# A change to a kernel

A Trainium2 kernel in Tile for eight cores. Each change is traced through the code before it is run; then its result is given, and at the end why.

## The inputs

From the reference program:

~~~python
kernel_name = 'mk_seq_postln_d1_jaxref_r8_d94f27'
~~~

The reference program's inputs, by name, type and shape, before any split over the cores:

~~~text
L0_attn_hidden_states: bfloat16 [1, 1024, 512]
L0_attn_in_proj_w: bfloat16 [18560, 512]
L0_attn_conv_w: bfloat16 [10240, 1, 4]
L0_attn_conv_b: bfloat16 [10240]
L0_attn_dt_bias: bfloat16 [128]
L0_attn_A_log: bfloat16 [128]
L0_attn_D: bfloat16 [128]
L0_attn_norm_w: bfloat16 [8192]
L0_attn_out_proj_w: bfloat16 [512, 8192]
L0_ffn_weight: bfloat16 [512, 512]
L0_ffn_bias: bfloat16 [512]
~~~

## The kernel

This version passes the check below. Parts that the changes do not touch are left out, as marked.

~~~python
import numpy as np
import concourse.bass as bass
import concourse.tile as tile
from concourse import mybir
BF = mybir.dt.bfloat16
F32 = mybir.dt.float32
I32 = mybir.dt.int32
ACT = mybir.ActivationFunctionType
OP = mybir.AluOpType
AX = mybir.AxisListType
ENG = mybir.EngineType
GROUPS = [list(range(8))]
ALL8 = ("core_a", "core_b", "hbm")
L = 1024
H = 512
NCH = 8
Q = 128
BLK = 256
NBLK = 4
HC = 16
HD = 64
CH = HC * HD
NX = 8
MAGIC = 1.5 * 2.0 ** 22
TIE = 2e-6
def input_shard_spec():
    return {
        "L0_attn_dt_bias": (ALL8,),
        "L0_attn_A_log": (ALL8,),
        "L0_attn_D": (ALL8,),
        "L0_attn_norm_w": (ALL8,),
        "L0_attn_out_proj_w": (None, ALL8),
        "L0_ffn_weight": (ALL8, None),
    }
def kernel(tc, ins, outs):
    nc = tc.nc
    pe, act, dve, pool, sp = nc.tensor, nc.scalar, nc.vector, nc.gpsimd, nc.sync
    hid = ins["L0_attn_hidden_states"]
    w_in = ins["L0_attn_in_proj_w"]
    conv_w = ins["L0_attn_conv_w"]
    conv_b = ins["L0_attn_conv_b"]
    out = outs[0]
    neg_scr = nc.dram_tensor("neg_scr", (128, 3, Q), BF)
    pos_scr = nc.dram_tensor("pos_scr", (128, 3, Q), BF)
    import contextlib
    with contextlib.ExitStack() as ex:
        cpool = ex.enter_context(tc.sbuf_pool(name="const", bufs=1))
        big = ex.enter_context(tc.sbuf_pool(name="big", bufs=1))
        work = ex.enter_context(tc.sbuf_pool(name="work", bufs=2))
        psa = ex.enter_context(tc.psum_pool(name="psa", bufs=4))
        psd = ex.enter_context(tc.psum_pool(name="psd", bufs=2))
        pss = ex.enter_context(tc.psum_pool(name="pss", bufs=2))
        ex.enter_context(tc.manual_schedule())
        onesb = cpool.tile([128, 512], BF, name="onesb")
        dve.memset(onesb[:], 1.0)
        hT = big.tile([128, 4, L], BF, name="hT")
        wbcT = big.tile([128, 4, 272], BF, name="wbcT")
        wxT = big.tile([128, 4, CH], BF, name="wxT")
        wgT = big.tile([128, 4, CH], BF, name="wgT")
        woT = big.tile([128, NX, H], BF, name="woT")
        wrow = cpool.tile([128, 2, H], BF, name="wrow")
        dtrow = cpool.tile([16, H], BF, name="dtrow")
        sp.dma_start_transpose(out=hT[:, :, 0:256], in_=hid[0, 0:256, :])
        pida = act.partition_id()
        act.dma_start(out=wrow[:], in_=w_in[16384:18432, :].rearrange("(g r p) f -> r p g f", g=2, r=8)
                      [bass.ds(pida, 1)].rearrange("o p g f -> (o p) g f"))
        act.dma_start(out=dtrow[:], in_=w_in[bass.ds(pida * 16 + 18432, 16), :])
        sp.dma_start_transpose(out=hT[:, :, 256:512], in_=hid[0, 256:512, :])
        sp.dma_start_transpose(out=hT[:, :, 512:1024], in_=hid[0, 512:1024, :])
        pid = sp.partition_id()
        for i in range(2):
            sp.dma_start_transpose(out=wxT[:, :, i * 512:(i + 1) * 512],
                                   in_=w_in[bass.ds(pid * 1024 + 8192 + i * 512, 512), :])
        for i in range(2):
            sp.dma_start_transpose(out=wgT[:, :, i * 512:(i + 1) * 512],
                                   in_=w_in[bass.ds(pid * 1024 + i * 512, 512), :])
        cwrow = cpool.tile([10, 128, 4], BF, name="cwrow")
        cbrow = cpool.tile([2, 128], BF, name="cbrow")
        nwrow = cpool.tile([8, 128], BF, name="nwrow")
        cb2 = cpool.tile([128, 512], BF, name="cb2")
        dve.memset(cb2[:], 0.0)
        hvec = cpool.tile([128, 3, HC], BF, name="hvec")
        cwf = conv_w[:, 0, :]
        act.dma_start(out=cwrow[0:2], in_=cwf[8192:10240, :].rearrange("(g r p) k -> r g p k", g=2, r=8)
                      [bass.ds(pida, 1)].rearrange("o g p k -> (o g) p k"))
        act.dma_start(out=cwrow[2:10], in_=cwf[bass.ds(pida * 1024, 1024), :].rearrange("(i p) k -> i p k", i=8))
        act.dma_start(out=cbrow[:], in_=conv_b[8192:10240].rearrange("(g r p) -> r g p", g=2, r=8)
                      [bass.ds(pida, 1)].rearrange("o g p -> (o g) p"))
        act.dma_start(out=hvec[:, 0, :], in_=ins["L0_attn_dt_bias"][:].partition_broadcast(128))
        act.dma_start(out=hvec[:, 1, :], in_=ins["L0_attn_A_log"][:].partition_broadcast(128))
        cbv = conv_b[bass.ds(pid * 1024, 1024)].rearrange("(i q d) -> q i d", q=2, d=64)
        for q in range(2):
            sp.dma_start(out=cb2[64 * q:64 * q + 1, :].rearrange("o (i d) -> o i d", d=64), in_=cbv[q:q + 1])
        sp.dma_start(out=hvec[:, 2, :], in_=ins["L0_attn_D"][:].partition_broadcast(128))
        sp.dma_start_transpose(out=woT[:], in_=ins["L0_attn_out_proj_w"][:, :])
# ... lines 96 to 103 stand in the diff
        for i in range(9):
            pe.matmul(warm[:], lhsT=onesb[:, 0:128], rhs=onesb[:], start=True, stop=True)
        ident = cpool.tile([128, 128], BF, name="ident")
        identf = cpool.tile([128, 128], F32, name="identf")
        id64 = cpool.tile([128, 64], BF, name="id64")
        triu = cpool.tile([128, 128], F32, name="triu")
        ntriu = cpool.tile([128, 128], F32, name="ntriu")
        tril1 = cpool.tile([128, 128], F32, name="tril1")
        ones = cpool.tile([128, 128], F32, name="ones")
        xbc = big.tile([128, 2, 3 + L], BF, name="xbc")
        xpre = big.tile([128, NX, 3 + L], BF, name="xpre")
        dl = cpool.tile([115, 2, NCH, Q], BF, name="dl")
        dr = [cpool.tile([115, 2, HC, 64], BF, name=f"dr{i}") for i in range(2)]
        dve.memset(ones[:], 1.0)
        pool.affine_select(out=ident[:], in_=onesb[:, 0:128], compare_op=OP.is_equal, fill=0.0, base=0,
                           pattern=[[-1, 128]], channel_multiplier=1)
        pool.affine_select(out=triu[:], in_=ones[:], compare_op=OP.is_ge, fill=0.0, base=0,
                           pattern=[[1, 128]], channel_multiplier=-1)
        pool.affine_select(out=tril1[:], in_=ones[:], compare_op=OP.is_gt, fill=0.0, base=0,
                           pattern=[[-1, 128]], channel_multiplier=1)
        dve.memset(xbc[:, :, 0:3], 0.0)
        dve.memset(xpre[:, :, 0:3], 0.0)
        dve.memset(dr[0][0:112, 0], 0.0)
        dve.tensor_tensor(id64[:], ident[:, 0:64], ident[:, 64:128], op=OP.add)
        dve.tensor_copy(identf[:], ident[:])
        dve.tensor_scalar(ntriu[:], triu[:], -1.0, None, op0=OP.mult)
        dve.tensor_copy(dl[64:115].rearrange("p a c j -> p (a c) j"),
                        onesb[64:115, 0:128].unsqueeze(1).broadcast_to((51, 2 * NCH, Q)))
        for k in range(2):
            pool.affine_select(out=dl[0:64, k], in_=onesb[0:64, 0:128].unsqueeze(1).broadcast_to((64, NCH, Q)),
                               compare_op=OP.is_ge, fill=0.0,
                               base=-(1 + 64 * k), pattern=[[0, NCH], [1, Q]], channel_multiplier=-1)
        pool.affine_select(out=dr[0][0:64, 0], in_=dr[0][0:64, 0], compare_op=OP.not_equal, fill=-1e30, base=0,
                           pattern=[[0, HC], [1, 64]], channel_multiplier=-1)
        for k in range(3):
            pool.affine_select(out=dr[0][64:112, 0], in_=dr[0][64:112, 0], compare_op=OP.not_equal, fill=1.0,
                               base=16 * k, pattern=[[1, HC], [0, 64]], channel_multiplier=-1)
        pcw = cpool.tile([128, 4, 10], F32, name="pcw")
        pcb = cpool.tile([128, 2], F32, name="pcb")
        pnw = cpool.tile([128, 8], F32, name="pnw")
        diagb = big.tile([128, 2, 4, 128], BF, name="diagb")
        diagx = big.tile([128, NX, 4, 64], BF, name="diagx")
        def make_diagx(i, eng):
            for k in range(4):
                eng.tensor_scalar(diagx[:, i, k, :], id64[:], pcw[:, k, 2 + i:3 + i], None, op0=OP.mult)
        bcT = big.tile([128, 2, L], BF, name="bcT")
        def proj_bc(b):
            ps = psa.tile([128, 2, BLK], F32, name="pre", tag="a")
            for u in range(2):
                for k in range(4):
                    pe.matmul(ps[:, u, :], lhsT=wbcT[:, k, u * 128:u * 128 + 128], rhs=hT[:, k, b * BLK:b * BLK + BLK],
                              start=(k == 0), stop=(k == 3))
            dve.tensor_copy(xbc[:, :, 3 + b * BLK:3 + b * BLK + BLK], ps[:])
        def conv_bc(u, hf):
            t0 = hf * 512
            ps = psa.tile([128, 512], F32, name="cbc", tag="a")
            for k in range(4):
                pe.matmul(ps[:], lhsT=diagb[:, u, k, :], rhs=xbc[:, u, t0 + k:t0 + k + 512],
                          start=(k == 0), stop=(k == 3))
            act.activation(bcT[:, u, t0:t0 + 512], ps[:], ACT.Silu, bias=pcb[:, u:u + 1])
        def params_T():
            pp = pss.tile([128, 4, 10], BF, name="pp", tag="s")
            for k in range(4):
                pe.transpose(pp[:, k, :], cwrow[:, :, k], ident[0:10, 0:10])
            dve.tensor_copy(pcw[:], pp[:])
            for i in range(2):
                for k in range(4):
                    dve.tensor_scalar(diagb[:, i, k, :], ident[:], pcw[:, k, i:i + 1], None, op0=OP.mult)
            pb_ = pss.tile([128, 2], BF, name="ppb", tag="s")
            pe.transpose(pb_[:], cbrow[:], ident[0:2, 0:2])
            dve.tensor_copy(pcb[:], pb_[:])
        for u in range(2):
            pw = psa.tile([128, 4, 128], BF, name="pw", tag="a")
            for k in range(4):
                pe.transpose(pw[:, k, :], wrow[:, u, k * 128:k * 128 + 128], ident[:])
            if u == 0:
                dve.tensor_copy(wbcT[:, :, 0:128], pw[:])
            else:
                act.activation(wbcT[:, :, 128:256], pw[:], ACT.Copy)
        pw = pss.tile([128, 4, 16], BF, name="pwd", tag="s")
        for k in range(4):
            pe.transpose(pw[:, k, :], dtrow[:, k * 128:k * 128 + 128], ident[0:16, 0:16])
        act.activation(wbcT[:, :, 256:272], pw[:], ACT.Copy)
# ... lines 187 to 194 left out
        for c in range(NCH):
            for k in range(4):
                pe.matmul(dtp[:, c, :], lhsT=hT[:, k, c * Q:(c + 1) * Q], rhs=wbcT[:, k, 256:272],
                          start=(k == 0), stop=(k == 3))
        dtv = cpool.tile([128, NCH, HC], F32, name="dtv")
        dve.tensor_tensor(dtv[:], dtp[:], hvec[:, 0, :].unsqueeze(1).broadcast_to((128, NCH, HC)), op=OP.add)
# ... lines 201 to 205 left out
        dve.tensor_scalar(ldt[:], dt[:], 2.0 ** -100, 2.0 ** 40, op0=OP.max, op1=OP.mult)
        act.activation(ldt[:], ldt[:], ACT.Ln)
        adt = cpool.tile([128, NCH, HC], F32, name="adt")
        dve.scalar_tensor_tensor(adt[:], dt[:], -1.0, aexp[:].unsqueeze(1).broadcast_to((128, NCH, HC)),
                                 op0=OP.mult, op1=OP.mult)
# ... lines 211 to 213 left out
        for hf in range(2):
            for u in range(2):
                conv_bc(u, hf)
        spl = cpool.tile([128, 2, 3, Q], BF, name="spl")
        edec = cpool.tile([128, 3, NCH, HC], F32, name="edec")
        ecum, etot = edec[:, 0], edec[:, 2]
        xsc = cpool.tile([128, NCH, HC], F32, name="xsc")
        def load_cum(c):
            for k in range(2):
                sp.dma_start(out=dr[c % 2][112:115, k],
                             in_=pos_scr[c * 16:c * 16 + 16, :, k * 64:k * 64 + 64].rearrange("h s i -> s h i"))
        def decays():
            cpt = psd.tile([128, 2, 128], F32, name="cpt", tag="d")
            pe.matmul(cpt[:, 0, :], lhsT=adt2, rhs=ntriu[:], start=True, stop=False)
            pe.matmul(cpt[:, 0, :], lhsT=ldt[:].rearrange("p c h -> p (c h)"), rhs=identf[:], start=False, stop=True)
            pe.matmul(cpt[:, 1, :], lhsT=adt2, rhs=triu[:], start=True, stop=True)
            cps = psd.tile([128, 3, 128], F32, name="cps", tag="d")
            pe.matmul(cps[:, 0, :], lhsT=triu[:], rhs=adt2, start=True, stop=True)
            pe.matmul(cps[:, 1, :], lhsT=tril1[:], rhs=adt2, start=True, stop=True)
            pe.matmul(cps[:, 2, :], lhsT=ones[:], rhs=adt2, start=True, stop=True)
            r1 = cpool.tile([128, 2, Q], F32, name="r1")
            r2 = cpool.tile([128, 2, Q], F32, name="r2")
            dve.tensor_scalar(r1[:, 0, :], cpt[:, 0, :], -40.0 * float(np.log(2.0)), None, op0=OP.add)
            dve.tensor_copy(r1[:, 1, :], cpt[:, 1, :])
            dve.tensor_copy(spl[:, :, 0, :], r1[:])
            dve.tensor_tensor(r2[:], r1[:], spl[:, :, 0, :], op=OP.subtract)
            dve.tensor_copy(spl[:, :, 1, :], r2[:])
            dve.tensor_tensor(r2[:], r2[:], spl[:, :, 1, :], op=OP.subtract)
            dve.tensor_copy(spl[:, :, 2, :], r2[:])
            sp.dma_start(out=neg_scr[:, :, :], in_=spl[:, 0])
            sp.dma_start(out=pos_scr[:, :, :], in_=spl[:, 1])
            for k in range(2):
                for s in range(3):
                    sp.dma_start(out=dl[64 + s * 16:80 + s * 16, k, :, :],
                                 in_=neg_scr[:, s, :].rearrange("(c h) j -> h c j", h=HC))
                if k == 0:
                    load_cum(0)
            load_cum(1)
            dve.tensor_copy(dr[0][0:112, 1], dr[0][0:112, 0])
            dve.tensor_copy(dr[1][0:112, 0], dr[0][0:112, 0])
            dve.tensor_copy(dr[1][0:112, 1], dr[0][0:112, 0])
            return cps
        def edecays(cps):
            act.activation(edec[:].rearrange("p a c h -> p a (c h)"), cps[:], ACT.Exp)
            dve.tensor_tensor(xsc[:], dt[:], edec[:, 1], op=OP.mult)
        xtok = [None] * NCH
        sgate = [None] * NCH
        def a_proj(b):
            t0 = b * BLK
            for g in range(4):
                ps = psa.tile([128, 2, BLK], F32, name="pre", tag="a")
                for u in range(2):
                    i = 2 * g + u
                    for k in range(4):
                        pe.matmul(ps[:, u, :], lhsT=wxT[:, k, i * 128:(i + 1) * 128], rhs=hT[:, k, t0:t0 + BLK],
                                  start=(k == 0), stop=(k == 3))
                dve.tensor_copy(xpre[:, 2 * g:2 * g + 2, 3 + t0:3 + t0 + BLK], ps[:])
                yield 2048
        def a_conv(c):
            xtok[c] = work.tile([128, CH], BF, name="xtok", bufs=4)
            xv = xtok[c][:].rearrange("p (i q d) -> p q i d", q=2, d=64)
            ps = [psa.tile([128, NX, 64], F32, name=f"cx{q}", tag="a") for q in range(2)]
            for q in range(2):
                r = slice(64 * q, 64 * q + 64)
                pe.matmul(ps[q][:], lhsT=onesb[r, 0:128], rhs=cb2[r, :], start=True, stop=False)
            for i in range(NX):
                if i == 4:
                    yield 1300
                for k in range(4):
                    for q in range(2):
                        r = slice(64 * q, 64 * q + 64)
                        pe.matmul(ps[q][:, i, :], lhsT=xpre[r, i, c * Q + k:c * Q + k + Q], rhs=diagx[r, i, k, :],
                                  start=False, stop=(k == 3 and i == NX - 1))
            for q in range(2):
                act.activation(xv[:, q], ps[q][:], ACT.Silu)
            if c > 1:
                make_xd(c)
                make_dx(c)
            yield 2600
        def a_gate(c):
            sgate[c] = work.tile([128, CH], BF, name="sgate", bufs=4)
            for hf in range(2):
                ps = psa.tile([128, 512], F32, name="gt", tag="a")
                for k in range(4):
                    pe.matmul(ps[:], lhsT=hT[:, k, c * Q:c * Q + Q], rhs=wgT[:, k, hf * 512:hf * 512 + 512],
                              start=(k == 0), stop=(k == 3))
                act.activation(sgate[c][:, hf * 512:hf * 512 + 512], ps[:], ACT.Silu)
                yield 2048
        def a_second(b):
            yield from a_conv(2 * b)
            yield from a_conv(2 * b + 1)
            yield from a_gate(2 * b)
# ... lines 306 to 313 stand in the diff
        mt = [None] * NCH
        xdt = [None] * NCH
        dxt = [None] * NCH
        yt = [None] * NCH
        rstd = [None] * NCH
        def heads(ap):
            return ap.rearrange("p (h d) -> p h d", d=HD)
        def bc(v):
            return v.unsqueeze(2).broadcast_to((v.shape[0], v.shape[1], HD))
        def g_and_btok(hf):
            ps = pss.tile([128, 4, Q], F32, name="gp", tag="s")
            pb = pss.tile([128, 4, Q], BF, name="bt", tag="s")
            for u in range(4):
                c = 4 * hf + u
                ts_ = slice(c * Q, c * Q + Q)
                pe.matmul(ps[:, u, :], lhsT=bcT[:, 0, ts_], rhs=bcT[:, 1, ts_], start=True, stop=True)
                pe.transpose(pb[:, u, :], bcT[:, 0, ts_], ident[:])
            dve.tensor_copy(gmask[:, 4 * hf:4 * hf + 4, :], ps[:])
            dve.tensor_copy(btok[:, 4 * hf:4 * hf + 4, :], pb[:])
        def diffs(c):
            le = work.tile([128, HC, Q], BF, name="lexp", bufs=3)
            expd[c] = le
            d = dr[c % 2]
            for k in range(2):
                for hh in range(2):
                    ps = psd.tile([128, 8, 64], F32, name="dif", tag="d")
                    pe.matmul(ps[:], lhsT=dl[:, k, c, :], rhs=d[:, k, hh * 8:hh * 8 + 8, :], start=True, stop=True)
                    act.activation(le[:, hh * 8:hh * 8 + 8, k * 64:k * 64 + 64], ps[:], ACT.Exp)
                    yield 512
            if c + 2 < NCH:
                load_cum(c + 2)
        def make_m(c):
            mt[c] = work.tile([128, HC, Q], BF, name="m")
            dve.tensor_tensor(mt[c][:], expd[c][:], gmask[:, c, :].unsqueeze(1).broadcast_to((128, HC, Q)), op=OP.mult)
        def make_xd(c):
            if c < NCH - 1:
                xdt[c] = work.tile([128, CH], BF, name="xd")
                pool.tensor_tensor(heads(xdt[c][:]), heads(xtok[c][:]), bc(xsc[:, c, :]), op=OP.mult)
        def make_dx(c):
            dxt[c] = work.tile([128, CH], BF, name="dx")
            pool.tensor_tensor(heads(dxt[c][:]), heads(xtok[c][:]), bc(hvec[:, 2, :]), op=OP.mult)
        yps = [None] * NCH
        parts = [None] * NCH
        def transp(c):
            yp = psa.tile([128, NX, 128], BF, name="yp", tag="a")
            for i in range(NX):
                pe.transpose(yp[:, i, :], yt[c][:, i * 128:i * 128 + 128], ident[:])
            yT = work.tile([128, NX, 128], BF, name="yT")
            act.activation(yT[:], yp[:], ACT.Copy)
            yps[c] = yT
        def outproj(c):
            op = psa.tile([128, H], F32, name="op", tag="a")
            for i in range(NX):
                pe.matmul(op[:], lhsT=yps[c][:, i, :], rhs=woT[:, i, :], start=(i == 0), stop=(i == NX - 1))
            parts[c] = work.tile([128, H], F32, name="part", bufs=4)
            if c < NCH - 1:
                act.activation(parts[c][:], op[:], ACT.Copy, scale=rstd[c][:])
            else:
# ... lines 372 to 433 stand in the diff
        def weave(g1, g2, n):
            g1, g2 = iter(g1), iter(g2)
            live = True
            while live:
                live = False
                for _ in range(n):
                    if next(g1, None) is not None:
                        live = True
                        yield 1
# ... lines 443 to 454 stand in the diff
            e = pl.tile(shape, I32, name=nm + "e")
            m = pl.tile(shape, F32, name=nm + "m")
            dve.tensor_scalar(e[:], v.bitcast(I32), 0x7F800000, None, op0=OP.bitwise_and)
            dve.tensor_scalar(m[:], e[:].bitcast(F32), 1.0, MAGIC, op0=OP.max, op1=OP.mult)
            t = pl.tile(shape, F32, name=nm + "t")
            dve.tensor_tensor(t[:], v, m[:], op=OP.add)
            dve.tensor_tensor(t[:], t[:], m[:], op=OP.subtract)
            return t
        mhalf = cpool.tile([128, 1], F32, name="mhalf")
        pool.memset(mhalf[:], -0.5)
        def rsqrt(v, scale, nm, pl):
            n = v.shape[0]
            a = pl.tile([n, 1], F32, name=nm + "a")
            r = pl.tile([n, 1], F32, name=nm + "r")
            pool.tensor_scalar(a[:], v, scale, 1e-5, op0=OP.mult, op1=OP.add)
            pool.tensor_tensor(r[:], a[:], mhalf[0:n, :], op=OP.pow)
            return r
        wqT_own = cpool.tile([128, 4, 64], BF, name="wqT_own")
        wqt = cpool.tile([128, 2, 128], BF, name="wqt")
        wqT = cpool.tile([128, 4, 8, 64], BF, name="wqT")
        def prep_ffn_weight():
            wamax = cpool.tile([128, 2], F32, name="wamax")
            dve.tensor_reduce(wamax[:], wq_in[:], AX.X, OP.max, apply_absolute_value=True)
            wscale = cpool.tile([128, 2], F32, name="wscale")
            dve.tensor_scalar(wscale[:], wamax[:], 1.0 / 6.0, None, op0=OP.mult)
            winv = cpool.tile([128, 2], F32, name="winv")
            dve.reciprocal(winv[:], wscale[:])
            wv = cpool.tile([128, 2, 128], F32, name="wv")
            for g in range(2):
                dve.tensor_scalar(wv[:, g, :], wq_in[:, g, :], winv[:, g:g + 1], TIE, op0=OP.mult, op1=OP.subtract)
            wg = to_grid(wv[:], [128, 2, 128], "wg", cpool)
            for g in range(2):
                dve.tensor_scalar(wqt[:, g, :], wg[:, g, :], wscale[:, g:g + 1], None, op0=OP.mult)
        def pass_ffn_weight():
            wqp = psa.tile([128, 2, 128], BF, name="wqp", tag="a")
            for g in range(2):
                pe.transpose(wqp[:, g, :], wqt[:, g, :], ident[:])
            for g in range(2):
                dve.tensor_copy(wqT_own[:].rearrange("p (u g) o -> p g u o", g=2)[:, g],
                                wqp[:, g, :].rearrange("p (o u) -> p u o", u=2))
            gather_ffn_weight()
        def gather_ffn_weight():
            with tc.collective(replica_groups=GROUPS, shared_outs=[wqT[:]], sems=1) as cc:
                inc = cc.remote_dma_broadcast_einops(wqT[:], wqT_own[:], remote_sem=cc.sems[0],
                                                     repeat="R p k o -> S p k R o")
                cc.wait_inc(cc.sems[0], inc, acquire=[wqT[:]])
        def fold_norm():
            pn = psa.tile([128, 8], BF, name="ppn", tag="a")
            pe.transpose(pn[:], nwrow[:], ident[0:8, 0:8])
# ... lines 504 to 509 stand in the diff
        run(a_conv(1))
        for hf in range(2):
            g_and_btok(hf)
        run(a_gate(0))
        edecays(cps)
        make_xd(0)
        make_dx(0)
        fold_norm()
        prep_ffn_weight()
        run(weave((v for g in (diffs(0), diffs(1)) for v in g), a_proj(1), 2))
# ... lines 520 to 526 stand in the diff
                ds = ([diffs(c + 1)] if c > 0 else []) + [diffs(c + 2)] + ([diffs(c + 3)] if c == 4 else [])
                fill = weave((v for g in ds for v in g), a_proj(b) if c > 0 else iter(()), 2)
            elif b < NBLK:
# ... lines 530 to 632 stand in the diff
~~~

## The check

Each version is built for the chip and then run in the instruction-level simulator with its race detector on. The run must end, and the outputs must be finite and agree with the reference within bounds. A version can fail by a data race, a semaphore race, a deadlock, NaN or inf, wrong values, a read of memory that it has not written, or a refusal by the build. The simulator fills memory that was never written with NaN and refuses most reads of bytes that still belong to an earlier tile. Tile gives a tile its slot at its first write; tiles of one tag take their slots in the order in which the code first writes them, while other ready work may be reordered; a deadlock over slots is found when the kernel is built.

## Change 1, to the kernel above

~~~diff
--- before.py
+++ after.py
@@ -96,8 +96,8 @@
         sp.dma_start(out=nwrow[:], in_=ins["L0_attn_norm_w"][:].rearrange("(i p) -> i p", i=8))
         wq_in = cpool.tile([128, 2, 128], BF, name="wq_in")
         fbias = cpool.tile([128, H], BF, name="fbias")
-        hown = cpool.tile([96, H], BF, name="hown")
-        hown6 = cpool.tile([16, H], BF, name="hown6")
+        hown = cpool.tile([64, H], BF, name="hown")
+        hown2 = cpool.tile([48, H], BF, name="hown2")
         h8 = cpool.tile([128, H], BF, name="h8")
         sp.dma_start(out=wq_in[:], in_=ins["L0_ffn_weight"][:, :].rearrange("o (u g i) -> (o u) g i", u=2, g=2))
         warm = psd.tile([128, 512], F32, name="warm", tag="d")
@@ -306,8 +306,8 @@
             yield from a_gate(2 * b + 1)
         S = big.tile([128, CH], F32, name="S")
         Sb = [big.tile([128, CH], BF, name=f"Sb{i}") for i in range(2)]
-        xattn = cpool.tile([96, H], F32, name="xattn")
-        xlast = cpool.tile([32, H], F32, name="xlast")
+        xattn = cpool.tile([64, H], F32, name="xattn")
+        xlast = cpool.tile([64, H], F32, name="xlast")
         gmask = cpool.tile([128, NCH, Q], BF, name="gmask")
         btok = cpool.tile([128, NCH, Q], BF, name="btok")
         expd = [None] * NCH
@@ -372,62 +372,106 @@
                 dve.scalar_tensor_tensor(parts[c][:], op[:], rstd[c][:], h8[:], op0=OP.mult, op1=OP.add)
         def exchange(c):
             part = parts[c]
-            dst = xattn[16 * c:16 * c + 16, :] if c < 6 else xlast[16 * c - 96:16 * c - 80, :]
+            dst = xattn[16 * c:16 * c + 16, :] if c < 4 else xlast[16 * c - 64:16 * c - 48, :]
             with tc.collective(replica_groups=GROUPS, shared_outs=[dst], shared_ins=[part[:]], sems=1) as cc:
                 inc = cc.remote_dma_broadcast_einops(dst, part[:], remote_sem=cc.sems[0],
                                                      reduce="R (S t) f -> S t f", op=OP.add)
                 cc.wait_inc(cc.sems[0], inc, acquire=[dst], acquire_for_writing=[part[:]])
-        def slot(c):
-            ts_ = slice(c * Q, c * Q + Q)
-            if c < NCH - 1:
-                for hf in range(2):
-                    hs = slice(hf * 512, hf * 512 + 512)
-                    st = pss.tile([128, 512], F32, name="st", tag="s")
-                    pe.matmul(st[:], lhsT=btok[:, c, :], rhs=xdt[c][:, hs], start=True, stop=True)
-                    if c > 0:
-                        dve.tensor_tensor(S[:, hs], S[:, hs], st[:], op=OP.add)
-                    else:
-                        dve.tensor_copy(S[:, hs], st[:])
-                act.activation(Sb[c % 2][:], S[:], ACT.Copy)
-                if c + 1 < NCH - 1:
-                    pool.tensor_tensor(heads(S[:]), heads(S[:]), bc(etot[:, c + 1, :]), op=OP.mult)
-                yield
-            t1 = dxt[c]
-            if c > 0:
-                t1 = work.tile([128, CH], BF, name="t1")
-                for hf in range(2):
-                    hs = slice(hf * 512, hf * 512 + 512)
-                    yo = pss.tile([128, 512], F32, name="yo", tag="s")
-                    pe.matmul(yo[:], lhsT=bcT[:, 1, ts_], rhs=Sb[(c - 1) % 2][:, hs], start=True, stop=True)
-                    dve.tensor_tensor(heads(t1[:, hs]), heads(yo[:]), bc(ecum[:, c, hf * 8:hf * 8 + 8]), op=OP.mult)
-                yield
-                if c < NCH - 1:
-                    transp(c - 1)
-                    yield
-                dve.tensor_tensor(t1[:], t1[:], dxt[c][:], op=OP.add)
-            y = work.tile([128, CH], BF, name="y")
-            yt[c] = y
-            ss = work.tile([128, 2], F32, name="ss")
-            sq = work.tile([128, 512], BF, name="sq")
+        def state(c):
             for hf in range(2):
                 hs = slice(hf * 512, hf * 512 + 512)
-                yd = pss.tile([128, 512], F32, name="yd", tag="s")
-                for h in range(8):
-                    hh = hf * 8 + h
-                    pe.matmul(yd[:, h * 64:h * 64 + 64], lhsT=mt[c][:, hh, :], rhs=xtok[c][:, hh * 64:hh * 64 + 64],
-                              start=True, stop=True)
+                st = pss.tile([128, 512], F32, name="st", tag="s")
+                pe.matmul(st[:], lhsT=btok[:, c, :], rhs=xdt[c][:, hs], start=True, stop=True)
+                if c > 0:
+                    dve.tensor_tensor(S[:, hs], S[:, hs], st[:], op=OP.add)
+                else:
+                    dve.tensor_copy(S[:, hs], st[:])
+            act.activation(Sb[c % 2][:], S[:], ACT.Copy)
+            if c + 1 < NCH - 1:
+                pool.tensor_tensor(heads(S[:]), heads(S[:]), bc(etot[:, c + 1, :]), op=OP.mult)
+        def y_off(c):
+            t1 = work.tile([128, CH], BF, name="t1")
+            for hf in range(2):
+                hs = slice(hf * 512, hf * 512 + 512)
+                yo = pss.tile([128, 512], F32, name="yo", tag="s")
+                pe.matmul(yo[:], lhsT=bcT[:, 1, c * Q:c * Q + Q], rhs=Sb[(c - 1) % 2][:, hs], start=True, stop=True)
+                dve.tensor_tensor(heads(t1[:, hs]), heads(yo[:]), bc(ecum[:, c, hf * 8:hf * 8 + 8]), op=OP.mult)
+            return t1
+        def y_diag(c, hf, t1, dx_on_pe):
+            hs = slice(hf * 512, hf * 512 + 512)
+            yd = pss.tile([128, 512], F32, name="yd", tag="s")
+            if dx_on_pe:
+                pe.matmul(yd[:], lhsT=ident[:], rhs=dxt[c][:, hs], start=True, stop=False)
+            for h in range(8):
+                hh = hf * 8 + h
+                pe.matmul(yd[:, h * 64:h * 64 + 64], lhsT=mt[c][:, hh, :], rhs=xtok[c][:, hh * 64:hh * 64 + 64],
+                          start=not dx_on_pe, stop=(h == 7) if dx_on_pe else True)
+            y = yt[c]
+            if t1 is None:
+                dve.tensor_tensor(y[:, hs], yd[:], sgate[c][:, hs], op=OP.mult)
+            else:
                 dve.tensor_tensor(y[:, hs], yd[:], t1[:, hs], op=OP.add)
-                dve.tensor_tensor(y[:, hs], y[:, hs], sgate[c][:, hs], op=OP.mult)
-                act.activation(sq[:], y[:, hs], ACT.Square, accum_out=ss[:, hf:hf + 1])
+        def y_gate(c, hs):
+            dve.tensor_tensor(yt[c][:, hs], yt[c][:, hs], sgate[c][:, hs], op=OP.mult)
+        def y_square(c):
+            ss = work.tile([128, 1], F32, name="ss")
+            sq = work.tile([128, CH], BF, name="sq", bufs=1)
+            act.activation(sq[:], yt[c][:], ACT.Square, accum_out=ss[:])
+            rstd[c] = rsqrt(ss[:], 1.0 / CH, "rg", work)
+        ALLC = slice(0, CH)
+        def slot(c):
+            yt[c] = work.tile([128, CH], BF, name="y")
+            state(c)
+            yield
+            t1 = None
+            if c > 0:
+                t1 = y_off(c)
                 yield
-            if c == NCH - 1:
                 transp(c - 1)
+                yield
+                dve.tensor_tensor(t1[:], t1[:], dxt[c][:], op=OP.add)
+            for hf in range(2):
+                y_diag(c, hf, t1, c == 0)
+                yield
             if c > 0:
+                y_gate(c, ALLC)
                 outproj(c - 1)
+                if c % 2 == 0:
+                    exchange(c - 1)
                 yield
-            rst = work.tile([128, 1], F32, name="rst")
-            pool.tensor_tensor(rst[:], ss[:, 0:1], ss[:, 1:2], op=OP.add)
-            rstd[c] = rsqrt(rst[:], 1.0 / CH, "rg", work)
+            y_square(c)
+        def last_slots():
+            c = NCH - 2
+            yt[c] = work.tile([128, CH], BF, name="y")
+            yt[c + 1] = work.tile([128, CH], BF, name="y")
+            state(c)
+            t1 = y_off(c)
+            transp(c - 1)
+            y_diag(c, 0, t1, True)
+            y_diag(c, 1, t1, True)
+            y_gate(c, ALLC)
+            t1 = y_off(c + 1)
+            outproj(c - 1)
+            exchange(c - 1)
+            y_diag(c + 1, 0, t1, True)
+            y_diag(c + 1, 1, t1, True)
+            y_square(c)
+            transp(c)
+            y_gate(c + 1, slice(0, 512))
+            y_gate(c + 1, slice(512, CH))
+            outproj(c)
+            exchange(c)
+            c += 1
+            yp = psa.tile([128, NX, 128], BF, name="yp", tag="a")
+            yT = work.tile([128, NX, 128], BF, name="yT")
+            for hf in range(2):
+                for i in range(4 * hf, 4 * hf + 4):
+                    pe.transpose(yp[:, i, :], yt[c][:, i * 128:i * 128 + 128], ident[:])
+                dve.tensor_copy(yT[:, 4 * hf:4 * hf + 4, :], yp[:, 4 * hf:4 * hf + 4, :])
+            yps[c] = yT
+            y_square(c)
+            outproj(c)
+            exchange(c)
         def run(gen):
             for _ in gen:
                 pass
@@ -443,12 +487,18 @@
                 if next(g2, None) is not None:
                     live = True
                     yield 1
-        def braid(main, fill, late, n):
+        def braid(main, fill, late, n, side=None):
             fl = iter(fill)
+            for _ in range(n):
+                next(fl, None)
             for _ in main:
                 for _ in range(n):
                     next(fl, None)
-            run(fl)
+                    if side is not None:
+                        next(side, None)
+            for _ in fl:
+                if side is not None:
+                    next(side, None)
             for g in late:
                 run(g)
         def to_grid(v, shape, nm, pl):
@@ -504,6 +554,67 @@
             dve.tensor_copy(pnw[:], pn[:])
             for i in range(NX):
                 dve.tensor_scalar(woT[:, i, :], woT[:, i, :], pnw[:, i:i + 1], None, op0=OP.mult)
+        def layer_stats(src, n, nm):
+            st = cpool.tile([n, 6], F32, name=nm + "s")
+            mv = cpool.tile([n, 2], F32, name=nm + "v")
+            dve.bn_stats(st[:], src)
+            dve.bn_aggr(mv[:], st[:])
+            return mv, rsqrt(mv[:, 1:2], 1.0, nm, cpool)
+        fbuf = cpool.tile([64, 4, H], F32, name="fbuf")
+        def ffn(x0, n, nm, result):
+            if nm == "p":
+                dve.tensor_tensor(x0, x0, hown[:], op=OP.add)
+                yield
+            bufs = [fbuf[0:n, k, :] for k in range(4)]
+            mv, rs = layer_stats(x0, n, nm + "l")
+            yield
+            d = bufs[0]
+            am = cpool.tile([n, 5], F32, name=nm + "am")
+            dve.tensor_scalar(d, x0, mv[:, 0:1], None, op0=OP.subtract)
+            dve.tensor_reduce(am[:, 0:1], d, AX.X, OP.max, apply_absolute_value=True)
+            yield
+            dve.reciprocal(am[:, 1:2], am[:, 0:1])
+            dve.tensor_scalar(am[:, 4:5], rs[:], 2.0, None, op0=OP.mult)
+            dve.tensor_scalar(am[:, 2:3], am[:, 1:2], 6.0, am[:, 4:5], op0=OP.mult, op1=OP.max)
+            v = bufs[1]
+            dve.tensor_scalar(v, d, am[:, 2:3], TIE, op0=OP.mult, op1=OP.subtract)
+            yield
+            e, m = bufs[2], bufs[3]
+            dve.tensor_scalar(e.bitcast(I32), v.bitcast(I32), 0x7F800000, None, op0=OP.bitwise_and)
+            dve.tensor_scalar(m, e, 1.0, MAGIC, op0=OP.max, op1=OP.mult)
+            yield
+            dve.tensor_tensor(v, v, m, op=OP.add)
+            yield
+            xq = cpool.tile([n, H], BF, name=nm + "q")
+            dve.tensor_tensor(xq[:], v, m, op=OP.subtract)
+            yield
+            dve.tensor_scalar(am[:, 3:4], am[:, 0:1], rs[:], 3.0, op0=OP.mult, op1=OP.min)
+            dve.tensor_scalar(am[:, 3:4], am[:, 3:4], 1.0 / 6.0, None, op0=OP.mult)
+            dve.scalar_tensor_tensor(d, d, rs[:], fbias[0:n, :], op0=OP.mult, op1=OP.add)
+            yield
+            qp = psa.tile([128, 4, n], BF, name="qp", tag="a")
+            for i in range(4):
+                pe.transpose(qp[:, i, :], xq[:, i * 128:i * 128 + 128], ident[0:n, 0:n])
+            qT = cpool.tile([128, 4, n], BF, name=nm + "qT")
+            dve.tensor_scalar(qT[:], qp[:], 6.0, -6.0, op0=OP.min, op1=OP.max)
+            yield
+            fp = psa.tile([n, H], F32, name="fp", tag="a")
+            for i in range(4):
+                pe.matmul(fp[:], lhsT=qT[:, i, :], rhs=wqT[:, i].rearrange("p r o -> p (r o)"),
+                          start=(i == 0), stop=(i == 3))
+            dve.scalar_tensor_tensor(d, fp[:], am[:, 3:4], d, op0=OP.mult, op1=OP.add)
+            mv, rs = layer_stats(d, n, nm + "k")
+            yield
+            mine = cpool.tile([n, H], BF, name=nm + "o")
+            dve.tensor_scalar(mine[:], d, mv[:, 0:1], rs[:], op0=OP.subtract, op1=OP.mult)
+            result.append(mine)
+        def gather(every, mine):
+            with tc.collective(replica_groups=GROUPS, shared_outs=[every], sems=1) as cc:
+                inc = cc.remote_dma_broadcast_einops(every, mine[:], remote_sem=cc.sems[0],
+                                                     repeat="R p f -> S p R f")
+                cc.wait_inc(cc.sems[0], inc, acquire=[every])
+        first = []
+        first_pass = ffn(xattn[:], 64, "p", first)
         run(a_proj(0))
         cps = decays()
         run(a_conv(0))
@@ -520,7 +631,7 @@
         make_xd(1)
         make_dx(1)
         make_m(0)
-        for c in range(NCH):
+        for c in range(NCH - 2):
             b = c // 2 + 1
             fill = []
             if c % 2 == 0 and b < NBLK:
@@ -530,103 +641,33 @@
                 gs = [a_conv(2 * b), a_conv(2 * b + 1), a_gate(2 * b)] + ([a_gate(2 * b + 1)] if c == 5 else [])
                 fill = (v for g in gs for v in g)
             late = [a_gate(c + 1)] if c in (0, 2, 4) else []
-            braid(slot(c), fill, late, 2 if c % 2 == 0 else 1)
+            braid(slot(c), fill, late, 2 if c % 2 == 0 else 1, first_pass if c == 5 else None)
             if c == 0:
                 sp.dma_start(out=fbias[:], in_=ins["L0_ffn_bias"][:].partition_broadcast(128))
-                sp.dma_start(out=hown6[:], in_=hid[0, bass.ds(pid * 16 + 128 * 6, 16), :])
                 sp.dma_start(out=h8[:], in_=hid[0, 896:1024, :])
-                for u in range(6):
-                    sp.dma_start(out=hown[16 * u:16 * u + 16, :], in_=hid[0, bass.ds(pid * 16 + 128 * u, 16), :])
+                for u in range(7):
+                    t = hown[16 * u:16 * u + 16, :] if u < 4 else hown2[16 * u - 64:16 * u - 48, :]
+                    sp.dma_start(out=t, in_=hid[0, bass.ds(pid * 16 + 128 * u, 16), :])
             if c == 1:
                 pass_ffn_weight()
             if c == 2:
                 act.activation(h8[:], h8[:], ACT.Copy, scale=0.125)
             if c + 1 < NCH:
                 make_m(c + 1)
-            if c > 0:
+            if c % 2 == 1:
                 exchange(c - 1)
-        def layer_stats(src, n, nm):
-            st = cpool.tile([n, 6], F32, name=nm + "s")
-            mv = cpool.tile([n, 2], F32, name=nm + "v")
-            dve.bn_stats(st[:], src)
-            dve.bn_aggr(mv[:], st[:])
-            return mv, rsqrt(mv[:, 1:2], 1.0, nm, cpool)
-        def ffn_first(x0, n, nm):
-            pair = [work.tile([n, 2, H], F32, name=nm + f"b{k}", tag="lexp" if nm == "p" else "m",
-                              bufs=3 if nm == "p" else 2) for k in range(2)]
-            bufs = [pair[k // 2][:, k % 2, :] for k in range(4)]
-            mv, rs = layer_stats(x0, n, nm + "l")
-            yield
-            d = bufs[0]
-            am = cpool.tile([n, 4], F32, name=nm + "am")
-            dve.tensor_scalar(d, x0, mv[:, 0:1], None, op0=OP.subtract)
-            dve.tensor_reduce(am[:, 0:1], d, AX.X, OP.max, apply_absolute_value=True)
-            yield
-            dve.tensor_scalar(am[:, 1:2], am[:, 0:1], rs[:], 3.0, op0=OP.mult, op1=OP.min)
-            dve.reciprocal(am[:, 2:3], am[:, 1:2])
-            dve.tensor_scalar(am[:, 2:3], am[:, 2:3], 6.0, rs[:], op0=OP.mult, op1=OP.mult)
-            v = bufs[1]
-            dve.tensor_scalar(v, d, am[:, 2:3], TIE, op0=OP.mult, op1=OP.subtract)
-            yield
-            e, m = bufs[2], bufs[3]
-            dve.tensor_scalar(e.bitcast(I32), v.bitcast(I32), 0x7F800000, None, op0=OP.bitwise_and)
-            dve.tensor_scalar(m, e, 1.0, MAGIC, op0=OP.max, op1=OP.mult)
-            yield
-            dve.tensor_tensor(v, v, m, op=OP.add)
-            yield
-            xq = cpool.tile([n, H], BF, name=nm + "q")
-            dve.tensor_tensor(xq[:], v, m, op=OP.subtract)
-            yield
-            dve.tensor_scalar(am[:, 3:4], am[:, 1:2], 1.0 / 6.0, None, op0=OP.mult)
-            dve.scalar_tensor_tensor(d, d, rs[:], fbias[0:n, :], op0=OP.mult, op1=OP.add)
-            return xq, d, am
-        def ffn_second(xq, d, am, n, nm):
-            qp = psa.tile([128, 4, n], BF, name="qp", tag="a")
-            for i in range(4):
-                pe.transpose(qp[:, i, :], xq[:, i * 128:i * 128 + 128], ident[0:n, 0:n])
-            qT = cpool.tile([128, 4, n], BF, name=nm + "qT")
-            dve.tensor_scalar(qT[:], qp[:], 6.0, -6.0, op0=OP.min, op1=OP.max)
-            fp = psa.tile([n, H], F32, name="fp", tag="a")
-            for i in range(4):
-                pe.matmul(fp[:], lhsT=qT[:, i, :], rhs=wqT[:, i].rearrange("p r o -> p (r o)"),
-                          start=(i == 0), stop=(i == 3))
-            dve.scalar_tensor_tensor(d, fp[:], am[:, 3:4], d, op0=OP.mult, op1=OP.add)
-            mv, rs = layer_stats(d, n, nm + "k")
-            mine = cpool.tile([n, H], BF, name=nm + "o")
-            dve.tensor_scalar(mine[:], d, mv[:, 0:1], rs[:], op0=OP.subtract, op1=OP.mult)
-            return mine
-        def gather(every, mine):
-            with tc.collective(replica_groups=GROUPS, shared_outs=[every], sems=1) as cc:
-                inc = cc.remote_dma_broadcast_einops(every, mine[:], remote_sem=cc.sems[0],
-                                                     repeat="R p f -> S p R f")
-                cc.wait_inc(cc.sems[0], inc, acquire=[every])
-        def finish_gen(gen, steps=None):
-            k = 0
-            while steps is None or k < steps:
-                try:
-                    next(gen)
-                except StopIteration as e:
-                    return e.value
-                k += 1
+        make_m(NCH - 1)
+        every1 = hT[0:64].rearrange("p k (a f) -> p (k a) f", a=2)
+        every2 = wxT[0:64].rearrange("p k (a f) -> p (k a) f", a=2)
         ov = out[0].rearrange("(c r t) f -> c t r f", c=NCH, r=8)
-        every1 = hT[0:96].rearrange("p k (a f) -> p (k a) f", a=2)
-        every2 = wxT[0:32].rearrange("p k (a f) -> p (k a) f", a=2)
-        transp(NCH - 1)
-        dve.tensor_tensor(xattn[:], xattn[:], hown[:], op=OP.add)
-        g1 = ffn_first(xattn[:], 96, "p")
-        finish_gen(g1, 4)
-        outproj(NCH - 1)
-        exchange(NCH - 1)
-        q1 = finish_gen(g1)
-        dve.tensor_tensor(xlast[0:16, :], xlast[0:16, :], hown6[:], op=OP.add)
-        mine1 = ffn_second(*q1, 96, "p")
-        g2 = ffn_first(xlast[:], 32, "r")
-        finish_gen(g2, 2)
-        gather(every1, mine1)
-        q2 = finish_gen(g2)
-        mine2 = ffn_second(*q2, 32, "r")
-        gather(every2, mine2)
-        for c in range(NCH - 2):
-            (sp if c % 2 == 0 else act).dma_start(out=ov[c], in_=every1[16 * c:16 * c + 16])
-        for c in range(2):
-            (sp if c % 2 == 0 else act).dma_start(out=ov[6 + c], in_=every2[16 * c:16 * c + 16])
+        run(first_pass)
+        gather(every1, first[0])
+        for c in range(4):
+            sp.dma_start(out=ov[c], in_=every1[16 * c:16 * c + 16])
+        last_slots()
+        dve.tensor_tensor(xlast[0:48, :], xlast[0:48, :], hown2[:], op=OP.add)
+        second = []
+        run(ffn(xlast[:], 64, "r", second))
+        gather(every2, second[0])
+        for c in range(4):
+            (sp if c % 2 == 0 else act).dma_start(out=ov[4 + c], in_=every2[16 * c:16 * c + 16])
~~~

### Trace

1. Hunks in order.
 - `hown` becomes [64, H] and `hown6` becomes `hown2` [48, H].
 - `xattn` is 64 rows (chunks 0-3) and `xlast` is 64 rows (chunks 4-7).
 - `exchange` splits at c < 4.
 - `slot` becomes `state`, `y_off`, `y_diag`, `y_gate`, `y_square`, with the D term optionally on PE. Tags touched are s, t1, y, ss and sq (`bufs=1`). `last_slots` handles chunks 6 and 7.
 - `braid` runs n fill steps before `main` and takes a `side`.
 - `ffn` replaces `ffn_first`/`ffn_second`, with `fbuf` [64, 4, H] in cpool.
 - The loop stops after c = 5. `first_pass` is woven into c = 5, and gather 1 goes into `hT[0:64]` before `last_slots`. Gather 2 goes into `wxT[0:64]`.

2. Rows. Destinations are 16c for c = 0..3 in `xattn`, and 16c-64 for c = 4..7, giving 0, 16, 32, 48 in `xlast`. Residual loads: u = 0..3 fill `hown` 0..63, and u = 4..6 fill `hown2` 0..47. Chunk 7 gets its residual from `h8` in `outproj`, scaled by 0.125 at c = 2 and summed over eight cores. `xlast[0:48]` plus `hown2` therefore covers exactly the chunks that still need it. Outputs `ov[c]` and `ov[4 + c]` take (16, 8, 512) slices from (64, 8, 512) views, so shapes agree.

3. Is every exchange issued once and before its reader? Odd c issues `exchange(c - 1)` after the braid: 0, 2, 4. Even c > 0 issues it in `slot`: 1, 3. `last_slots` issues 5, 6, 7. Each follows its `outproj`. `first_pass` starts at c = 5, after exchange(3) in slot 4, so all of `xattn` is covered by `acquire=[dst]`.

4. `y_diag` with PE addition. `pe.matmul(yd[:], lhsT=ident[:], rhs=dxt[c][:, hs], start=True, stop=False)` covers all 512 columns, one bank. The eight heads then use `start=False`, with stop on h = 7. The Trainium skill's PSUM page says a matmul without the first flag adds where the written-bit is set, and the opening matmul set it in every column. For the other chunks each head has `start=True` on disjoint columns; this clears bits but keeps data, and nothing accumulates later. Chunk 0 multiplies straight by `sgate`. Chunks 1-5 add dx into t1, and 6-7 add it on PE. No chunk counts D twice.

5. State recurrence. `state(5)` writes Sb[1], then scales S by etot[6]; `state(6)` adds and writes Sb[0]. `y_off(6)` reads Sb[1] and `y_off(7)` reads Sb[0]. `xdt[7]` is None and never read, because `state(7)` is not called.

6. Tail tags.
 - y: chunk 6 takes chunk 4's slot, freed by `transp(4)` in slot 5; chunk 7 takes chunk 5's, freed by `transp(5)` before `y_diag(7)`, with `y_square(5)` run when slot(5) is exhausted.
 - yT: chunk 7 takes chunk 5's, freed by `outproj(5)`.
 - m: `make_m(6)` comes from c = 5 and `make_m(7)` after the loop; chunk 7 replaces chunk 5, already used.
 - lexp 5, 6, 7 in c = 4 replace 2, 3, 4, whose `make_m` calls precede.
 - sgate 6 and 7 replace 2 and 3.

7. Does the prefill in `braid` invert slot order? At c = 1, n = 1. `a_conv(2)` part one runs first. After the state yield, part two runs; after the y_off yield, `a_conv(3)` part one; after the transp yield, `a_conv(3)` part two, which calls `make_dx(3)`. Tag dx has two buffers, so dx(3) needs dx(1). Its last reader, `dve.tensor_tensor(t1[:], t1[:], dxt[c][:], op=OP.add)`, is written only after that yield. Before the change part two came one main step later, after this add. So a real inversion is new, repeated at c = 3 (dx 5 over 3) and c = 5 (dx 7 over 5).

8. Is it a cycle? Pool's `make_dx(3)` waits for the DVE add of slot 1. That add needs y_off's two products, from PE and `ecum`, and dx(1), written by Pool earlier. Slot 1's Pool scaling of S precedes `make_dx(3)`. The conv fill puts no DVE work ahead of the add. Later Pool work is `y_square`'s rsqrt, not an input to the add. At c = 5, side step 2 puts its Pool rsqrt before `make_dx(7)`, and side step 3 on DVE reads `mv` but not `rs`. So DVE reaches the add without Pool and the slot is released. Tags are still first written in code order. There is no cycle over per-engine queues, only a stalled Pool. A builder holding all engines to one textual order would deadlock, but under `tc.manual_schedule()` the order holds per engine, so DVE can proceed while Pool waits.

9. xd: xd(3) needs xd(1), read in `state(1)` before the first yield. xtok has four buffers and a distance of at most two. Tag a: conv holds two of four banks across a yield, and yp, op, qp, fp are each evacuated in line.

10. FFN arithmetic. The scale was 6·rs/min(am·rs, 3), and now it is max(6/am, 2·rs), which is equal for positive am. `am` has five columns and all are written before reads: 1 and 4 before 2, then 3. A pointer scalar mixed with an immediate is already the form in use. `fbuf` is reused by the second pass in sequence, tracked by tile. Names p… and r… differ, so no one-buffer cpool tag waits on itself. For c = 5 there are seven side steps (six main yields plus one leftover fill of eight); `run(first_pass)` does the rest.

11. Are `hT` and `wxT` free when gathered? `a_gate(6)` and `a_gate(7)` read hT last, in c = 5; gather 1 follows with `shared_outs=[every]`, which declares the overwrite. wxT was last read by `a_proj(3)` in c = 4. Readers of the result follow `acquire=[every]`.

12. Bank sharing in the tail: the four later transposes into `yp` follow a DVE copy of the first half of that bank. The tile dependencies serialise same-bank pairs of two engines within one tile, so this costs time only.

13. Space: growth is essentially `fbuf`, 4·512·4 = 8192 bytes. big: 32768 + 2176 + 4108 + 16432 + 2048 + 4096 + 4096 + 8192 = 73916. work: 8192 + 8192 + 12288 + 8192 + 4096 + 4096 + 4096 + 8192 + 4096 + 4096 + 2048 = 67584. cpool's visible tiles are about 63.4 KiB. That makes roughly 201.6 KiB against the 208 KiB which the Trainium skill's SBUF page gives as usable. Margin is about 6.4 KiB; the left-out lines 187-213 hold a few small tiles, so an exact total cannot be formed.

14. Weighing: values, rows, banks and gathers close. The riskiest new access is `make_dx(3)` emitted ahead of the last read of dx(1); it closes because the add takes nothing from later Pool work. Space is the second risk. The forecast is a pass, with a slot deadlock as the main alternative.

Verdict before the run: it passes the check (chance of passing: 66 in 100).

### Result

The version passed the check.

## Why change 1 passed

A near version deadlocked:

~~~text
concourse.bass_interp.DeadlockException: Deadlock detected!
Tile pb1_1776 (needed by I-1873, InstTensorScalarPtr from kernel.py::584) is waiting for a slot of tag 'lexp' of pool 'work' (bufs=3); all of that tag's slots are held by lexp_1541, lexp_1611, pb0_1775.
If the tiles on a line above must be live at the same time, raise bufs= for their tag or give some of them another tag.
Core 0, ins I-1874, InstTensorScalarPtr from kernel.py::585 deadlocked waiting for instruction I-1873, InstTensorScalarPtr from kernel.py::584 to complete in instruction I-1874
[cut]
~~~

From that version to this one:

~~~diff
--- before.py
+++ after.py
@@ -561,11 +561,10 @@
             dve.bn_aggr(mv[:], st[:])
             return mv, rsqrt(mv[:, 1:2], 1.0, nm, cpool)
+        fbuf = cpool.tile([64, 4, H], F32, name="fbuf")
         def ffn(x0, n, nm, result):
             if nm == "p":
                 dve.tensor_tensor(x0, x0, hown[:], op=OP.add)
                 yield
-            pair = [work.tile([n, 2, H], F32, name=nm + f"b{k}", tag="lexp" if nm == "p" else "m",
-                              bufs=3 if nm == "p" else 2) for k in range(2)]
-            bufs = [pair[k // 2][:, k % 2, :] for k in range(4)]
+            bufs = [fbuf[0:n, k, :] for k in range(4)]
             mv, rs = layer_stats(x0, n, nm + "l")
             yield
~~~

The place that could most easily have broken is the scratch of the first `ffn` pass, which now runs as `side` inside `braid` for c = 5. At that point `ds` for c = 4 has already written the `lexp` tiles of chunks 5, 6 and 7, all three slots. Chunk 5's was read by `make_m(5)`. Chunk 6's is read by `make_m(c + 1)` after the c = 5 braid, and chunk 7's by `make_m(NCH - 1)` after the loop.

The near version put its scratch on tag `lexp`. Its message lists `lexp_1541`, `lexp_1611` and `pb0_1775` as holders and `pb1_1776` as waiting; since `make_m(5)` comes before the side pass, the two `lexp` tiles are those of chunks 6 and 7. `pb1` is first written by the `e.bitcast(I32)` operation in the fifth side step; counting from the diff's line 561, that is line 584, so it is I-1873. That DVE write is placed before the DVE `make_m(6)` that would free a slot, so it waits on work behind it; I-1874, the `m` line at 585, waits in turn. That a slot stays held until its tile's last access agrees with the message, which lists the two tiles not yet read as holders.

Here `fbuf = cpool.tile([64, 4, H], F32, name="fbuf")` holds no work slot. The earlier kernel could share `lexp` because `ffn_first` ran after the loop and every `make_m`.

On a chip. No chip run of this version is shown, and a pass in the simulator leaves that open.

The trace in hindsight. The forecast was right, but the deciding place was barely touched. Step 10 notes that `fbuf` is "reused by the second pass in sequence", and step 6 clears `lexp` among the chunks; neither says that two `lexp` tiles are still live during the side pass, nor that a separate tile is what avoids waiting on them. Step 14 names `make_dx(3)` as riskiest instead.

The counts recompute: seven side steps, 73916 and 67584 bytes, `make_dx(3)` ahead of the add in slot 1. Step 13 leaned on left-out lines 187-213 for the small tiles. The pass settles two open doubts: the space fits, and the step 7 inversion makes no deadlock in the check.

To carry over. When a computation is moved earlier so that it interleaves with a loop, list which tiles of every tag it borrows are still unread at that point, and check whether their last reader is placed later on the same engine than the borrowing write.
